# A change to a kernel

A Trainium2 kernel in raw Bass. Each change is traced through the code before it is run; then its result is given, and at the end why.

## The inputs

From the reference program:

~~~python
kernel_name = 'mk_lm_tower_d4_tok_ids256_r4_a9d2ee'
~~~

The reference program's inputs, by name, type and shape:

~~~text
x: int32 [16, 256]
L0_tok_emb: float32 [50257, 64]
L0_tok_W: float32 [64, 64, 9]
L0_tok_b: float32 [64]
L0_attn_Wq: float32 [64, 64]
L0_attn_Wkv: float32 [128, 64]
L0_attn_Wproj: float32 [64, 64]
L0_attn_bproj: float32 [64]
L0_ffn_route_id: int32 [64]
L0_ffn_Wi: float32 [128, 64]
L0_ffn_bi: float32 [128]
L0_ffn_Wr: float32 [2, 16, 128, 128]
L0_ffn_br: float32 [2, 16, 128]
L0_ffn_Ws: float32 [2, 1, 128, 128]
L0_ffn_bs: float32 [2, 1, 128]
L0_ffn_Wo: float32 [64, 128]
L0_ffn_bo: float32 [64]
L1_attn_Wq: float32 [64, 64]
L1_attn_bq: float32 [64]
L1_attn_Wk: float32 [64, 64]
L1_attn_bk: float32 [64]
L1_attn_Wv: float32 [64, 64]
L1_attn_bv: float32 [64]
L1_attn_Wl: float32 [64, 64]
L1_attn_bl: float32 [64]
L1_attn_gamma: float32 [64]
L1_attn_beta: float32 [64]
L1_ffn_gamma: float32 [64]
L1_ffn_beta: float32 [64]
L1_ffn_Wr: float32 [64, 8]
L1_ffn_br: float32 [8]
L1_ffn_W1: float32 [8, 64, 128]
L1_ffn_b1: float32 [8, 128]
L1_ffn_W2: float32 [8, 128, 64]
L1_ffn_b2: float32 [8, 64]
L2_attn_W_Q: float32 [256, 64]
L2_attn_W_K: float32 [64, 64]
L2_attn_W_V: float32 [64, 64]
L2_attn_wq: float32 [4, 64]
L2_attn_wk: float32 [64]
L2_attn_wv: float32 [64]
L2_attn_Wg0: float32 [64, 128]
L2_attn_bg0: float32 [64]
L2_attn_Wg1: float32 [64, 128]
L2_attn_bg1: float32 [64]
L2_attn_Wout: float32 [64, 128]
L2_attn_bout: float32 [64]
L2_ffn_router_w: float32 [8, 64]
L2_ffn_w1: float32 [8, 64, 64]
L2_ffn_b1: float32 [8, 64]
L2_ffn_w2: float32 [8, 64, 64]
L2_ffn_b2: float32 [8, 64]
L3_attn_h0: float32 [64, 64, 1]
L3_attn_numerators: float32 [2, 64, 64, 8]
L3_attn_denumerator: float32 [64, 64, 8]
L3_ffn_attention_mask: float32 [8, 1, 1, 1024]
L3_ffn_wr: float32 [64, 1]
L3_ffn_br: float32 [1]
L3_ffn_w1: float32 [64, 256]
L3_ffn_b1: float32 [256]
L3_ffn_w2: float32 [256, 64]
L3_ffn_b2: float32 [64]
~~~

## The kernel

This version passes the check below. Parts that the changes do not touch are left out, as marked.

~~~python
from contextlib import ExitStack
import concourse.bass as bass
from concourse import mybir
F32 = mybir.dt.float32
BF16 = mybir.dt.bfloat16
I32 = mybir.dt.int32
ALU = mybir.AluOpType
ACT = mybir.ActivationFunctionType
AX = mybir.AxisListType.X
P = 128
B, T, D = 16, 256, 64
CHUNKS = B // 2
U = T // P
G4 = 2 * U
CW = G4 * D
W = 4
ITERS = CHUNKS // W
# ... lines 18 to 23 left out
def bcast(ap, axis, n):
    ap = ap.unsqueeze(axis)
    shape = list(ap.shape)
    shape[axis] = n
    return ap.broadcast_to(shape)
# ... lines 29 to 42 left out
def staircase(engine, stages, depth, then=None):
    def one_round(it, ahead):
        for n in range(W - 1, W - 1 + depth):
            staircase_step(stages, it, n)
            if ahead and n >= depth:
                staircase_step(stages, it + 1, n - depth)
            if then:
                then(it, ahead, n)
# ... lines 51 to 57 left out
        nc.tensor.transpose(bank[:, 0:P], C["ident"], C["ident"])
# ... lines 59 to 65 left out
class NormBuffers:
    def __init__(self, nc, ctx, prefix):
        def buf(name, shape):
            return ctx.enter_context(nc.sbuf_tensor(f"{prefix}_{name}", shape, F32))
        n = W * G4
        self.st = buf("halves", [P, n, 6])
        self.gap, self.mean, self.var, self.rstd = (buf(x, [P, n]) for x in ("gap", "mean", "var", "rstd"))
        self.xc, self.xn = buf("xc", [P, W, G4, D]), buf("xn", [P, W, G4, D])
class Norm:
    def __init__(self, nc, prefix, buffers):
        self.S = semaphores(nc, prefix, NORM_SEMAPHORES)
        self.st, self.gap, self.mean, self.var, self.rstd, self.xc, self.xn = (
            buffers.st, buffers.gap, buffers.mean, buffers.var, buffers.rstd, buffers.xc, buffers.xn)
        self.prepared, self.centre_only = False, False
        self.gain, self.eps = 1.0, EPS
def norm_stats(nc, v, S, x_of, N, it):
    for w in range(W):
        for g in range(G4):
            ins = nc.vector.bn_stats(N.st[:, w * G4 + g, :], x_of(w)[:, g, :])
    ins.then_inc(S["norm_halves"], 1)
    v.wait_ge(S["norm_halves"], it + 1)
    mean_e, mean_o, m2_e, m2_o = (N.st[:, :, k] for k in (1, 4, 2, 5))
    nc.vector.tensor_tensor(N.gap[:], mean_e, mean_o, ALU.subtract).then_inc(S["norm_sums"], 1)
    nc.vector.tensor_tensor(N.mean[:], mean_e, mean_o, ALU.add).then_inc(S["norm_sums"], 1)
    nc.vector.tensor_tensor(N.var[:], m2_e, m2_o, ALU.add).then_inc(S["norm_sums"], 1)
    v.wait_ge(S["norm_sums"], it * 3 + 3)
    nc.vector.tensor_tensor(N.gap[:], N.gap[:], N.gap[:], ALU.mult).then_inc(S["norm_scaled"], 1)
    nc.vector.tensor_scalar(N.mean[:], N.mean[:], 0.5, None, ALU.mult).then_inc(S["norm_scaled"], 1)
    nc.vector.tensor_scalar(N.var[:], N.var[:], N.gain / D, N.eps, ALU.mult, ALU.add).then_inc(S["norm_scaled"], 1)
    v.wait_ge(S["norm_scaled"], it * 3 + 3)
    nc.vector.scalar_tensor_tensor(N.var[:], N.gap[:], N.gain * 0.25, N.var[:], ALU.mult, ALU.add).then_inc(S["norm_var"], 1)
def norm_rstd(nc, pool, S, C, N, it):
    pool.wait_ge(S["norm_var"], it + 1)
    nc.gpsimd.tensor_tensor(N.rstd[:], N.var[:], C.minus_half[:], ALU.pow).then_inc(S["norm_rstd"], 1)
def norm_centre(nc, v, S, x_of, N, xc):
    for w in range(W):
        nc.vector.tensor_tensor(xc[:, w], x_of(w), bcast(N.mean[:, w * G4:(w + 1) * G4], 2, D), ALU.subtract)\
            .then_inc(S["norm_centred"], 1)
def norm_apply(nc, v, S, x_of, N, xc, xn, it):
    norm_centre(nc, v, S, x_of, N, xc)
    for w in range(W):
        v.wait_ge(S["norm_centred"], it * W + w + 1)
        v.wait_ge(S["norm_rstd"], it + 1)
        nc.vector.tensor_tensor(xn[:, w], xc[:, w], bcast(N.rstd[:, w * G4:(w + 1) * G4], 2, D), ALU.mult)\
            .then_inc(S["normed"], 1)
def prepare_next(nc, v, H, C, stats, apply):
    N, x_of = C.next_norm, lambda w: groups(chunk_of(H, 0, w))
    N.prepared = True
# ... lines 114 to 121 left out
def token_convolution(nc, H, PS, C, dram):
    with ExitStack() as ctx:
        S = semaphores(nc, "tok",
                        "const ids windows_read winT_low winT_high winT_ps0 winT_ps1 winT2_low winT2_high "
                        "tailT yT_ps yT y_ps h_new")
        sb = lambda name, shape, dt=F32: ctx.enter_context(nc.sbuf_tensor(name, shape, dt))
# ... lines 128 to 132 left out
        yT = sb("tok_yT", [P, W, U * P])
# ... lines 134 to 162 left out
        def _(pe):
            ident = C["ident"]
            pe.wait_ge(C.sem("base"), C.count("base"))
# ... lines 166 to 197 left out
                nc.tensor.matmul(PS[w][:, 1, 0:U * P], w_tail, tailT[:, w], start=False, stop=True).then_inc(S["yT_ps"], 1)
            def turn_y(c):
                w = c % W
                pe.wait_ge(S["yT"], c + 1)
                for u in range(U):
                    at = slice(u * P, (u + 1) * P)
                    ins = nc.tensor.transpose(PS[w][:, 0, at], yT[:, w, at], ident)
                ins.then_inc(S["y_ps"], 1)
# ... lines 206 to 223 left out
            v.wait_ge(C.sem("base"), C.count("base"))
# ... lines 225 to 240 left out
def linear_attention(nc, H, PS, C, dram):
    with ExitStack() as ctx:
        S = semaphores(nc, "lin",
                        "ones qk_ps neg expneg qk ctx_ps cm attn_ps den inv aT proj_ps proj h_new xT_ps xT v_ps "
                        "v1")
        sb = lambda name, shape, dt=F32: ctx.enter_context(nc.sbuf_tensor("lin_" + name, shape, dt))
        N, xc, xn = C.norm, C.norm.xc, C.norm.xn
        S.update(N.S)
        xT = sb("xT", [P, W, U, P])
# ... lines 250 to 257 left out
        hx = lambda it: (lambda w: groups(chunk_of(H, it, w)))
# ... lines 259 to 313 left out
                nc.vector.tensor_tensor(x, x, groups(num[:, w]), ALU.add).then_inc(S["h_new"], 1)
# ... lines 315 to 343 left out
        def _(pe):
            ident = C["ident"]
            pe.wait_ge(C.sem("base"), C.count("base"))
            pe.wait_ge(C.sem("early"), C.count("early"))
            def turn_x(it, w):
                pe.wait_ge(S["normed"], it * W + w + 1)
                if later(it):
                    pe.wait_ge(S["h_new"], it * W + (w + 1 - W))
                for u in range(U):
                    ins = nc.tensor.transpose(PS[w][:, 0, u * P:(u + 1) * P],
                                              xn[:, w, 2 * u:2 * u + 2, :].rearrange("p g f -> p (g f)"), ident)
                ins.then_inc(S["xT_ps"], 1)
# ... lines 356 to 392 left out
SEGS = 2 * T // SEG
RW = 2 * HID + 2
class Experts:
    def __init__(self, nc, ctx, dram):
        self.nc, self.dram = nc, dram
        self.route = ctx.enter_context(nc.sbuf_tensor("rff_route", [1, CHUNKS * SEGS], I32))
# ... lines 399 to 402 left out
        self.bias = ctx.enter_context(nc.sbuf_tensor("rff_bias", [P, CHUNKS, 2, SEGS], F32))
# ... lines 404 to 422 left out
def routed_ffn(nc, H, PS, C, dram):
    with ExitStack() as ctx:
        S = semaphores(nc, "rff",
                        "h_new z0_ps z1_ps z0 z1 o_ps xT_ps xT hid_ps h0 h1 h2 oT_ps oT")
        sb = lambda name, shape, dt=F32: ctx.enter_context(nc.sbuf_tensor("rff_" + name, shape, dt))
        N, xc, xn = C.norm, C.norm.xc, C.norm.xn
        S.update(N.S)
        bias = C.experts.bias
        xT = sb("xT", [P, W, U * P])
# ... lines 432 to 435 left out
        hx = lambda it: (lambda w: groups(chunk_of(H, it, w)))
# ... lines 437 to 451 left out
        def _(v):
# ... lines 453 to 455 left out
            def normalise(it):
                norm_stats(nc, v, S, hx(it), N, it)
                norm_apply(nc, v, S, hx(it), N, xc, xn, it)
            def one_round(it, ahead):
                for l in range(2):
                    for w in range(W):
                        v.wait_ge(C.experts.added[it * W + w], 2)
                        v.wait_ge(S["z0_ps"] if l == 0 else S["z1_ps"], it * W + w + 1)
                        z = hT[l + 1][:, w].rearrange("p (j n) -> p j n", n=SEG)
                        nc.vector.tensor_tensor(z, PS[w][:, l, :].rearrange("p (j n) -> p j n", n=SEG),
                                                bcast(bias[:, it * W + w, l, :], 2, SEG), ALU.add)\
                            .then_inc(S["z0"] if l == 0 else S["z1"], 1)
                    if l == 0 and ahead:
                        normalise(it + 1)
                    elif l == 0:
                        prepare_next(nc, v, H, C, True, True)
                for w in range(W):
                    v.wait_ge(S["o_ps"], it * W + w + 1)
                    x = hx(it)(w)
                    nc.vector.tensor_tensor(x, x, groups(PS[w][:, 1, 0:CW]), ALU.add).then_inc(S["h_new"], 1)
                v.wait_ge(S["h_new"], it * W + W)
# ... lines 477 to 481 left out
        def _(act):
            act.wait_ge(C.sem("early"), C.count("early"))
            with act.Fori(0, ITERS) as it:
# ... lines 485 to 487 left out
                for w in range(W):
                    act.wait_ge(S["hid_ps"], (it * W + w) * 2 + 2)
                    nc.scalar.activation(hT[0][:, w].rearrange("p (h n) -> p h n", h=2), PS[w][:, :, 0:T], ACT.Relu,
                                         bias=C["rff_bi"]).then_inc(S["h0"], 1)
# ... lines 492 to 502 left out
        def _(pe):
            ident = C["ident"]
            first = C["rff_wi"]
# ... lines 506 to 539 left out
                    pe.wait_ge(C.sem("base"), C.count("base"))
# ... lines 541 to 545 left out
def batchnorm_attention(nc, H, PS, C, dram):
    with ExitStack() as ctx:
        S = semaphores(nc, "bna",
                        "zeros h_plus_x bn_var bn_rstd v_ps v score_ps top bound probT_ps probT_low inv out_ps "
                        "scaled attn FT no_sum lower_sum halves aggregated sum1_ps sum1_moved sum2 sum2_ps spread_ps "
                        "bn_mean bn_gap bn_spread bn_gain centred y_ps h_new xT_ps xT qk_ps qk prob probT_high aT_ps aT attnT_ps y")
        sb = lambda name, shape, dt=F32: ctx.enter_context(nc.sbuf_tensor("bna_" + name, shape, dt))
        N, xc, xn = C.norm, C.norm.xc, C.norm.xn
        S.update(N.S)
        xT = sb("xT", [P, W, U * P])
# ... lines 556 to 566 left out
        junk = sb("junk", [P, CHUNKS * T])
# ... lines 568 to 570 left out
        both = sb("both", [P, 2])
# ... lines 572 to 574 left out
        hx = lambda it: (lambda w: groups(chunk_of(H, it, w)))
# ... lines 576 to 583 left out
        def _(pool):
            nc.gpsimd.memset(q[:], 0.0).then_inc(S["zeros"], 1)
            nc.gpsimd.memset(v[:], 0.0).then_inc(S["zeros"], 1)
            def add_x(it):
                for w in range(W):
                    pool.wait_ge(S["normed"], it * W + w + 1)
                    x = hx(it)(w)
                    nc.gpsimd.tensor_tensor(x, x, xn[:, w], ALU.add).then_inc(S["h_plus_x"], 1)
# ... lines 592 to 601 left out
        def _(vec):
# ... lines 603 to 633 left out
            def channel_sums(it, w):
# ... lines 635 to 639 left out
                nc.vector.tensor_scalar(junk[lower, bass.ds(it * (W * T) + w * T, T)], of[lower, :], 0.0,
                                        running[:, bass.ds(c, 1)], ALU.add, ALU.add,
                                        accum_out=running[:, bass.ds(c + 1, 1)]).then_inc(S["lower_sum"], 1)
# ... lines 643 to 658 left out
            nc.vector.tensor_scalar(junk[upper, :], FT[upper, :], 0.0, total2[upper, :], ALU.add, ALU.add,
                                    accum_out=total1[upper, :]).then_inc(S["sum2"], 1)
# ... lines 661 to 689 left out
                nc.vector.tensor_tensor(H[:, at], H[:, at], y_banks[c % 3], ALU.add).then_inc(S["h_new"], 1)
# ... lines 691 to 697 left out
        def _(act):
# ... lines 699 to 703 left out
            def add_bqk(it, w):
                act.wait_ge(S["qk_ps"], it * W + w + 1)
                for half in range(2):
                    rows = slice(half * D, (half + 1) * D)
                    nc.scalar.activation(q[rows, w, half, :], PS[w][rows, 0, 0:T], ACT.Identity,
                                         bias=C["bna_bq"][rows, :])
                nc.scalar.activation(kT[:, w], PS[w][:, 0, T:2 * T], ACT.Identity, bias=C["bna_bk"])\
                    .then_inc(S["qk"], 1)
            def exponentials(it, w):
                act.wait_ge(S["bound"], it * W + w + 1)
                for s in range(4):
                    ins = nc.scalar.activation(prob[:, w, s, :], PS[w][:, s // 2, (s % 2) * T:(s % 2 + 1) * T],
                                               ACT.Exp, bias=top[:, w, s:s + 1], scale=1.0 / D,
                                               accum_out=total[:, w, s:s + 1])
# ... lines 718 to 738 left out
        def _(pe):
            ident = C["ident"]
            pe.wait_ge(C.sem("base"), C.count("base"))
            pe.wait_ge(C.sem("early"), C.count("early"))
            def turn_x(it, w):
                pe.wait_ge(S["normed"], it * W + w + 1)
                if later(it):
                    pe.wait_ge(S["FT"], it * W + (w + 1 - W))
                for u in range(U):
                    ins = nc.tensor.transpose(PS[w][:, 0, u * P:(u + 1) * P],
                                              xn[:, w, 2 * u:2 * u + 2, :].rearrange("p g f -> p (g f)"), ident)
                ins.then_inc(S["xT_ps"], 1)
# ... lines 751 to 785 left out
            def output(it, w):
                pe.wait_ge(S["aT"], it * W + w + 1)
                for u in range(U):
                    ins = nc.tensor.matmul(PS[w][:, 1, u * P:(u + 1) * P], aT[:, w, u * P:(u + 1) * P], C["bna_wl"],
                                           start=True, stop=True)
                ins.then_inc(S["out_ps"], 1)
# ... lines 792 to 832 left out
PAIR = 2 * T
# ... lines 834 to 838 left out
        self.logit, self.d, self.eq, self.first, self.rest, self.second, self.w = (
            sb("gate_" + x, wide) for x in ("logit", "d", "eq", "first", "rest", "second", "w"))
GATE_STEPS = 18
class Gating:
    def __init__(self, nc, v, S, prio, t):
        self.nc, self.v, self.S, self.t = nc, v, S, t
# ... lines 845 to 848 left out
    def first(self, it, ps, br):
# ... lines 850 to 881 left out
def gelu_moe(nc, H, PS, C, dram, pre, hid, again):
    per = P // hid
    SL = E8 // per
    plan = AHEAD[hid]
    with ExitStack() as ctx:
        S = semaphores(nc, pre,
                       "y_ps h_plus_x h_new gw_read yT b2_split b2 logit_ps exp gate parts parts_zero identb "
                       "gT_ps gT gelu gate_ps gw sel xT_ps xT hid_ps")
        sb = lambda name, shape, dt=F32: ctx.enter_context(nc.sbuf_tensor(f"{pre}_{name}", shape, dt))
        N, xc, xn = C.norm, C.norm.xc, C.norm.xn
        S.update(N.S)
        xT = sb("xT", [P, CHUNKS * T])
# ... lines 894 to 902 left out
        yT = sb("yT", [P, 2, PAIR])
        block = ctx.enter_context(nc.Block())
        hx = lambda it: (lambda w: groups(chunk_of(H, it, w)))
# ... lines 906 to 911 left out
        lane = lambda half, n=D: slice(half * D, half * D + n)
# ... lines 913 to 920 left out
        def _(pool):
            nc.gpsimd.memset(parts[:], 0.0).then_inc(S["parts_zero"], 1)
            def add_x(it):
                for w in range(W):
                    pool.wait_ge(S["normed"], it * W + w + 1)
                    x = hx(it)(w)
                    nc.gpsimd.tensor_tensor(x, x, xn[:, w], ALU.add).then_inc(S["h_plus_x"], 1)
# ... lines 928 to 934 left out
        def _(v):
# ... lines 936 to 959 left out
            def ahead(it, i):
# ... lines 961 to 979 left out
                nc.vector.tensor_tensor(x, x, y_bank[pair % 2], ALU.add).then_inc(S["h_new"], 1)
            v.wait_ge(C.sem(pre), C.count(pre))
            split(S["b2_split"], 0, C[pre + "_b2"], [b2b[:, k, :] for k in range(PARTS)], b2r)
            nc.vector.tensor_copy(identb[:], C["ident"]).then_inc(S["identb"], 1)
# ... lines 984 to 1031 left out
        def _(act):
            b1 = C[pre + "_b1"]
            def copy_x(it, k):
                act.wait_ge(S["xT_ps"], it * 2 + k + 1)
                out, x_bank = pair_of(xT, it * 2 + k), opening_bank if (it, k) == (0, 1) else ahead_bank
                if again:
                    ins = nc.scalar.activation(out, x_bank, ACT.Identity, bias=C[pre + "_beta"],
                                               scale=C[pre + "_gamma"])
# ... lines 1040 to 1074 left out
        def _(pe):
            ident = C["ident"]
            w1 = C[pre + "_w1"].rearrange("p (s n) -> p s n", s=SL)
            w2 = C[pre + "_w2"].rearrange("p (s f) -> p s f", s=SL)
            def turn_x(it, k):
                for w in (2 * k, 2 * k + 1):
                    pe.wait_ge(S["normed"], it * W + w + 1)
                    if it and k:
                        pe.wait_ge(S["xT"], it * 2 + 1)
                    for u in range(U):
                        at = (w % 2 * U + u) * P
                        ins = nc.tensor.transpose((opening_bank if (it, k) == (0, 1) else ahead_bank)[:, at:at + P],
                                                  xn[:, w, 2 * u:2 * u + 2, :].rearrange("p g f -> p (g f)"), ident)
                ins.then_inc(S["xT_ps"], 1)
# ... lines 1089 to 1104 left out
            def hidden(i):
                pair, s = steps[i]
                for half in range(2):
                    n = 2 * i + half
                    if n >= 3:
                        pe.wait_ge(S["gelu"], n - 2)
                    nc.tensor.matmul(hid_bank[n % 3], w1[lane(half), s, :], pair_of(xT, pair)[lane(half)],
                                     start=True, stop=True).then_inc(S["hid_ps"], 1)
# ... lines 1113 to 1120 left out
            def output(i):
                pair, s = steps[i]
                y = [y_bank[pair % 2][lane(half)] for half in range(2)]
                if s == 0:
                    if pair >= 2:
                        pe.wait_ge(S["h_new"], pair - 1)
                    for k in range(PARTS):
                        for half in range(2):
                            nc.tensor.matmul(y[half], b2b[lane(half, PW), k, :], pair_of(gT, pair)[lane(half, PW)],
                                             start=(k == 0), stop=False)
                for half in range(2):
                    pe.wait_ge(S["gw"], 2 * i + half + 1)
                    ins = nc.tensor.matmul(y[half], w2[:, s, :], gw[:, i % 2, half, :], start=False, stop=(s == SL - 1))
                ins.then_inc(S["gw_read"], 1)
# ... lines 1135 to 1140 left out
            pe.wait_ge(C.sem("base"), C.count("base"))
# ... lines 1142 to 1195 left out
def window_attention(nc, H, PS, C, dram):
    with ExitStack() as ctx:
        S = semaphores(nc, "win",
                        "zeros kv_ms kv_rms ms rms roped v pv_ps0 pv_ps1 tables masks mixed_ps mixed squares kv_sums square_sums kv_rmsed rmsed "
                        "rope_terms qT_ps qT score_ps top shifted prob probT_ps probT inv O0 O1 "
                        "back_terms0 back_terms1 turned0 turned1 OT_ps OT y_ps biased h_new xT_ps xT kv_ps kv q_ps kT_ps kT")
        sb = lambda name, shape, dt=F32: ctx.enter_context(nc.sbuf_tensor("win_" + name, shape, dt))
        N, xc, xn = C.norm, C.norm.xc, C.norm.xn
        S.update(N.S)
        xT = sb("xT", [P, W, T])
# ... lines 1206 to 1293 left out
        def _(vec):
# ... lines 1295 to 1304 left out
            nc.vector.tensor_copy(identb[:], C["ident"]).then_inc(S["masks"], 1)
# ... lines 1306 to 1348 left out
            def row_tops(c):
# ... lines 1350 to 1355 left out
                nc.vector.tensor_tensor(e[:, c % 2].rearrange("p (h b) k -> p h b k", h=2), s, bcast(t, 3, SPAN),
                                        ALU.subtract).then_inc(S["shifted"], 1)
            def scale_rows(c, half):
# ... lines 1359 to 1364 left out
                nc.vector.tensor_tensor(O[:, c % 2, :, half].rearrange("p (i g) f -> p i g f", i=2), o[:, :, :, 0:D],
                                        bcast(r, 3, D), ALU.mult).then_inc(S["O0"] if half == 0 else S["O1"], 1)
            def add_output(c):
                vec.wait_ge(S["y_ps"], 2 * c + 2)
                vec.wait_ge(S["biased"], c + 1)
                x = H[:, c * CW:(c + 1) * CW].rearrange("p (u h f) -> p u h f", u=U, h=2)
                nc.vector.tensor_tensor(x, x, PS[c % W][:, :, 0:U * D].rearrange("p h (u f) -> p u h f", u=U), ALU.add)\
                    .then_inc(S["h_new"], 1)
            def normalise(c):
                w = c - W
                if w < 0:
                    return
                at = slice(w * G4, (w + 1) * G4)
                vec.wait_ge(S["xT_ps"], w + 1)
                nc.vector.tensor_tensor(xc[:, w], x_of(c), bcast(N.mean[:, at], 2, D), ALU.subtract)\
                    .then_inc(S["norm_centred"], 1)
                vec.wait_ge(S["norm_centred"], c + 1)
                vec.wait_ge(S["norm_rstd"], 2)
                nc.vector.tensor_tensor(xn[:, w], xc[:, w], bcast(N.rstd[:, at], 2, D), ALU.mult)\
                    .then_inc(S["normed"], 1)
            def then(n):
                if n == 62:
                    norm_stats(nc, vec, S, lambda w: x_of(W + w), N, 1)
                if n == 588:
                    vec.wait_ge(S["h_new"], W)
                    vec.wait_ge(S["xT_ps"], CHUNKS)
# ... lines 1391 to 1398 left out
            vec.wait_ge(S["h_new"], CHUNKS)
        @block.scalar
        def _(act):
            act.wait_ge(C.sem("win"), C.count("win"))
            act.wait_ge(S["zeros"], 5)
            def copy_xT(c):
                act.wait_ge(S["xT_ps"], c + 1)
                nc.scalar.copy(xT[:, c % W], PS[c % W][:, 0, 0:T]).then_inc(S["xT"], 1)
# ... lines 1407 to 1420 left out
            def copy_qT(c):
                act.wait_ge(S["qT_ps"], c + 1)
                act.wait_ge(S["tables"], 3)
                for j in range(HEADS):
                    ins = nc.scalar.activation(
                        qT[:, c % 2, :, j, :].rearrange("p (u b) q -> p u b q", u=U),
                        PS[c % W][:, :, j * P:(j + 1) * P].rearrange("p u (b q) -> p u b q", q=BLK), ACT.Copy,
                        scale=wqk[:, j:j + 1])
# ... lines 1429 to 1445 left out
        def _(pe):
            ident = C["ident"]
            wq, wkv = C["win_qkv"][:, 0:HEADS * D], C["win_qkv"][:, HEADS * D:]
            pe.wait_ge(C.sem("win"), C.count("win"))
            def turn_x(c):
                w = c % W
                pe.wait_ge(S["normed"], c + 1)
                if c == 3:
                    pe.wait_ge(S["mixed"], 2)
                if c >= W:
                    pe.wait_ge(S["h_new"], c - W + 1)
                for u in range(U):
                    ins = nc.tensor.transpose(PS[w][:, 0, u * P:(u + 1) * P],
                                              xn[:, w, 2 * u:2 * u + 2, :].rearrange("p g f -> p (g f)"), ident)
                ins.then_inc(S["xT_ps"], 1)
            def keys_values(c):
                w = c % W
                pe.wait_ge(S["xT"], c + 1)
# ... lines 1464 to 1545 left out
            def output(c):
                w = c % W
                pe.wait_ge(S["OT"], c + 1)
                for u in range(U):
                    for j in range(HEADS):
                        for half in range(2):
                            ins = nc.tensor.matmul(PS[w][:, half, u * D:(u + 1) * D], OT[rows[half], c % 2, u, j].rearrange("p b q -> p (b q)"),
                                                   mixed[rows[half], j, :], start=(j == 0), stop=(j == HEADS - 1))
                            if u == 1 and j == HEADS - 1:
                                ins.then_inc(S["y_ps"], 1)
            def then(n):
# ... lines 1557 to 1564 left out
                if n == 560:
                    pe.wait_ge(S["h_new"], W + 1)
# ... lines 1567 to 1580 left out
PAIRS = D // 2
# ... lines 1582 to 1590 left out
class Denominators:
    def __init__(self, nc, ctx, work, dram):
# ... lines 1593 to 1596 left out
        sem = lambda name: ctx.enter_context(nc.semaphore("den_" + name))
        self.loaded, self.made, self.moved, self.power, self.inverted, self.ready = (
            sem(x) for x in ("loaded", "made", "moved", "power", "inverted", "ready"))
# ... lines 1600 to 1605 left out
    def transform(self, pe, C, s, to):
        if s == 0:
            pe.wait_ge(C.sem("coef"), C.count("coef"))
# ... lines 1609 to 1628 left out
        at = self.inv[:, s, k * P:(k + 1) * P]
        v.wait_ge(self.power, s + 1)
        self.nc.vector.reciprocal(at, at).then_inc(self.inverted, 1)
    def scale(self, v, s):
        v.wait_ge(self.inverted, 4 * s + 4)
        self.nc.vector.tensor_tensor(self.of(s), self.of(s), bcast(self.inv[:, s], 1, 2), ALU.mult).then_inc(self.ready, 1)
# ... lines 1635 to 1642 left out
def rational_convolution(nc, H, PS, C, dram):
    with ExitStack() as ctx:
        S = semaphores(nc, "rat",
                        "zeros coef_ps terms ht xf_ps xf nyq nyq_done hf_ps bias hf_re hf_im ends prod_ps prod_even "
                        "prod_odd prodT_ps x1 Y out_ps h_new")
        sb = lambda name, shape, dt=F32: ctx.enter_context(nc.sbuf_tensor("rat_" + name, shape, dt))
        N, xc, xn = C.norm, C.norm.xc, C.norm.xn
# ... lines 1650 to 1656 left out
        at = [D * D]
# ... lines 1658 to 1667 left out
        bias = sb("bias", [P, PAIRS])
# ... lines 1669 to 1675 left out
        def _(pool):
# ... lines 1677 to 1679 left out
            def ratio(s):
# ... lines 1681 to 1683 left out
                nc.gpsimd.tensor_tensor(to[:, 1], of[:, 0, 1], of[:, 1, 0], ALU.subtract).then_inc(S["ht"], 1)
# ... lines 1685 to 1693 left out
        def _(v):
            v.wait_ge(C.sem("rat"), C.count("rat"))
# ... lines 1696 to 1698 left out
            def at_nyquist():
# ... lines 1700 to 1704 left out
                for a in range(2):
                    nc.vector.tensor_reduce(nyq[:, a], nyq_terms[:, a], AX, ALU.add).then_inc(S["nyq"], 1)
# ... lines 1707 to 1725 left out
            def normalise(c):
                w = c - W
                at = slice(w * G4, (w + 1) * G4)
                v.wait_ge(S["xf_ps"], w + 1)
                nc.vector.tensor_tensor(xc[:, w], x_of(c), bcast(N.mean[:, at], 2, D), ALU.subtract)\
                    .then_inc(S["norm_centred"], 1)
                v.wait_ge(S["norm_centred"], c + 1)
                v.wait_ge(S["norm_rstd"], 2)
                nc.vector.tensor_tensor(xn[:, w], xc[:, w], bcast(N.rstd[:, at], 2, D), ALU.mult)\
                    .then_inc(S["normed"], 1)
# ... lines 1736 to 1744 left out
            for g in range(PAIRS // 2):
# ... lines 1746 to 1748 left out
                nc.vector.tensor_tensor(bias[:, two], im[:, :, 1, 0], level[:, two], ALU.add).then_inc(S["bias"], 1)
# ... lines 1750 to 1772 left out
            for k in range(2 * U):
# ... lines 1774 to 1776 left out
                nc.vector.tensor_tensor(x, x, banks[4 + k].rearrange("p (j h c) -> p h c j", h=2, c=CHUNKS), ALU.add)\
                    .then_inc(S["h_new"], 1)
        @block.scalar
        def _(act):
            act.wait_ge(C.sem("rat"), C.count("rat"))
# ... lines 1782 to 1790 left out
            for g in range(PAIRS // 2):
# ... lines 1792 to 1796 left out
                act.wait_ge(S["bias"], g + 1)
# ... lines 1798 to 1814 left out
        def _(pe):
            ident = C["ident"]
# ... lines 1817 to 1820 left out
            pe.wait_ge(C.sem("base"), C.count("base"))
            pe.wait_ge(C.sem("rat"), C.count("rat"))
# ... lines 1823 to 1830 left out
            def forward(c):
                pe.wait_ge(S["normed"], c + 1)
# ... lines 1833 to 1862 left out
            for l in range(LT):
# ... lines 1864 to 1867 left out
                cols = slice(l % 8 * D, (l % 8 + 1) * D)
# ... lines 1869 to 1881 left out
            for g in range(PAIRS // 2):
                if g >= 4:
                    pe.wait_ge(S["Y"], g - 3)
                for k in range(4):
                    m, c = 2 * g + k // 2, k % 2
                    ins = nc.tensor.transpose(banks[g % 4][:, k * P:(k + 1) * P], prod[:, c * PAIRS + m, :], ident)
                ins.then_inc(S["prodT_ps"], 1)
            for k in range(2 * U):
                u, nh = k // 2, k % 2
                pe.wait_ge(S["Y"], (nh + 1) * PAIRS // 4)
                for t in range(2):
                    for c in range(2):
                        ins = nc.tensor.matmul(banks[4 + k], back[:, t, c, u, :], Y[:, t, c, nh * 512:(nh + 1) * 512],
                                               start=(t + c == 0), stop=(t + c == 2))
                ins.then_inc(S["out_ps"], 1)
# ... lines 1897 to 1916 stand in the diff
        ys = sb("ys", [P, W, G4, D])
        block = ctx.enter_context(nc.Block())
        hx = lambda it: (lambda w: groups(chunk_of(H, it, w)))
        @block.sync
        def _(sp):
            ov = C.out.rearrange("(h c) (u p) f -> u h p c f", h=2, u=U)
            hv = H[:].rearrange("p (c u h f) -> p u h c f", c=CHUNKS, u=U, h=2)
            for r in range(ITERS):
                sp.wait_ge(S["h_new"], (r + 1) * W)
                for u in range(U):
                    for half in range(2):
                        c = slice(r * W, (r + 1) * W)
                        sp.dma_start(ov[u, half][:, c], hv[:, u, half, c]).then_inc(S["stored"], 16)
            sp.wait_ge(S["stored"], 16 * U * 2 * ITERS)
        @block.gpsimd
        def _(pool):
            def add_x(it):
                for w in range(W):
# ... lines 1935 to 1984 stand in the diff
                    s = bcast(scale[:, w].rearrange("p (h u) -> p u h", h=2), 3, D)
                    g4 = lambda ap: ap.rearrange("p (u h) f -> p u h f", u=U)
                    nc.vector.tensor_tensor(g4(ys[:, w]), g4(groups(PS[w][:, 1, 0:CW])), s, ALU.mult).then_inc(S["ys"], 1)
                for w in range(W):
                    v.wait_ge(S["ys"], it * W + w + 1)
# ... lines 1990 to 2071 stand in the diff
    def both(w):
        z = np.zeros((2, D, 2, w.shape[1]), w.dtype)
        z[0, :, 0], z[1, :, 1] = w, w
        return z.reshape(2 * D, 2 * w.shape[1])
    def each(w):
        z = np.zeros((2, D, 2, w.shape[1]), w.dtype)
        z[0, :, 0], z[1, :, 1] = w, w
        return z.reshape(2 * D, 2 * w.shape[1])
    def column(b):
        return np.concatenate([b] * (P // b.shape[0]))[:, None]
    def rows(b):
        return np.repeat(b.reshape(1, -1), P, axis=0)
    groups_ = {}
    c = groups_["base"] = {}
    c["ident"] = np.eye(P, dtype=f32)
    taps = x["L0_tok_W"].transpose(2, 1, 0).reshape(KS * D, D)
    main = taps[:KC * P].reshape(KC, P, D).transpose(1, 0, 2).reshape(P, KC * D)
# ... lines 2089 to 2096 left out
    c["rff_shared"] = x["L0_ffn_Ws"][:, 0].transpose(2, 0, 1).reshape(P, 2 * P)
# ... lines 2098 to 2104 left out
    c["bna_halves"] = np.concatenate([lower + upper, upper, lower - upper], axis=1).astype(f32)
# ... lines 2106 to 2109 left out
    c["prio"] = rows(np.arange(E8, 0, -1, dtype=f32))
# ... lines 2111 to 2114 left out
    for pre, hid, w1, b1, w2, b2, router, br in (
        ("m1", 128, x["L1_ffn_W1"], x["L1_ffn_b1"], x["L1_ffn_W2"], x["L1_ffn_b2"], x["L1_ffn_Wr"], x["L1_ffn_br"]),
        ("m2", 64, x["L2_ffn_w1"], x["L2_ffn_b1"], x["L2_ffn_w2"], x["L2_ffn_b2"], x["L2_ffn_router_w"].T,
         np.zeros(E8, f32)),
    ):
# ... lines 2120 to 2172 left out
    slot = np.arange(LT)
    freq = np.stack([2 * slot, 2 * slot + 1])
    time = np.arange(T)
# ... lines 2176 to 2181 left out
    c["rat_dft"] = forward.reshape(U, P, -1).transpose(1, 0, 2).reshape(P, -1).astype(f32)
    c["rat_back"] = inverse.reshape(U, P, 2, 2, LT).transpose(4, 2, 3, 0, 1).reshape(P, -1).astype(f32)
    half_inverse = 2 * inverse[:, 0]
    odd = np.einsum("tcl,tdk->lcdk", half_inverse, forward[:, 1])
    c["rat_sine"] = np.concatenate([np.zeros((1, LT)), odd[1:, 1, 0]]).astype(f32)
    c["rat_cosine"] = np.concatenate([odd[:, 0, 1], odd[:, 0, 0, :1]], axis=1).astype(f32)
    c["rat_bend"] = rows(odd[0, 1, 1]).astype(f32)
    den = np.concatenate([np.ones((D, D, 1), f32), x["L3_attn_denumerator"]], axis=2)
    num = np.concatenate([np.zeros((D, D, 1), f32), x["L3_attn_numerators"][0]], axis=2)
    tap = 2 * dt * np.arange(TAPS)[:, None] * slot
    quads = lambda parts: np.concatenate([np.concatenate([p, np.zeros((QUAD - len(p), p.shape[1]), p.dtype)])
                                          for p in parts])
    spectrum = quads([np.cos(tap), -np.sin(tap)] * 2).astype(f32)
    def pairs(a):
        return a.reshape(D, PAIRS, 2, -1).transpose(2, 0, 1, 3).reshape(P, -1)
    c["rat_a"], c["rat_b"] = pairs(den), pairs(num)
    c["rat_h0"] = pairs(x["L3_attn_h0"].reshape(D, D, 1))
    c["rat_signs"] = rows((-1.0) ** np.arange(TAPS)).astype(f32)
    groups_["coef"] = {"rat_spectrum": spectrum}
    c = groups_["dep"] = {}
    c["dep_w1"] = np.concatenate([each(x["L3_ffn_w1"][:, s * P:(s + 1) * P]) for s in range(SLABS)], axis=1)
    c["dep_wr"] = each(np.repeat(x["L3_ffn_wr"], P, axis=1))
    c["dep_w2"] = x["L3_ffn_w2"].reshape(SLABS, P, D).transpose(1, 0, 2).reshape(P, SLABS * D)
    c["dep_b1"] = x["L3_ffn_b1"].reshape(SLABS, P).T
# ... lines 2206 to 2212 stand in the diff
        for name, a in columns.items():
            if a.shape[0] < P:
                a = np.concatenate([a, np.zeros((P - a.shape[0], a.shape[1]), a.dtype)])
            columns[name] = a
            where[name] = (at, a.shape[1])
            at += a.shape[1]
        arrays["w_" + group] = np.ascontiguousarray(np.concatenate(list(columns.values()), axis=1))
        layout[group] = (at, where)
    ids = x["x"].reshape(2, CHUNKS, U, P)
    arrays["ids"] = np.ascontiguousarray(ids.transpose(3, 1, 2, 0).reshape(P, CHUNKS * G4))
    emb = x["L0_tok_emb"]
    arrays["emb"] = np.concatenate([emb[:1]] * (KS // 2) + [emb] + [emb[-1:]] * (KS // 2))
    weights = x["L0_ffn_Wr"].transpose(1, 3, 0, 2).reshape(EXPERTS * P, 2 * HID)
    biases = x["L0_ffn_br"].transpose(1, 2, 0).reshape(EXPERTS * P, 2)
    arrays["routed"] = np.concatenate([weights, biases], axis=1)
    route = x["L0_ffn_route_id"].astype(np.int32).reshape(2, CHUNKS, SEGS // 2)
    arrays["route"] = np.ascontiguousarray(route.transpose(1, 0, 2).reshape(1, -1))
    coef = lambda a: a.transpose(2, 1, 0).reshape(a.shape[2], D * D)
# ... lines 2231 to 2233 left out
class Packed:
    def __init__(self, nc, ctx, layout, dram):
        self.where, self.dram, self.tensors, self.rest, self.sems = layout, dram, {}, {}, {}
# ... lines 2237 to 2242 left out
        for group, (width, _) in layout.items():
            if group not in SLOT:
                self.tensors[group] = ctx.enter_context(nc.sbuf_tensor(f"w_{group}", [P, width], F32))[:]
            self.sems[group] = ctx.enter_context(nc.semaphore(f"loaded_{group}"))
    def load(self, sp, group):
        sp.dma_start(self.tensors[group], self.dram["w_" + group]).then_inc(self.sems[group], 16)
    def __getitem__(self, name):
        for group, (_, columns) in self.where.items():
# ... lines 2251 to 2254 left out
    def sem(self, group):
        return self.sems[group]
    def count(self, group):
        return 16
def tower(nc, dram, layout, out):
    with ExitStack() as ctx:
        H = ctx.enter_context(nc.sbuf_tensor("H", [P, CHUNKS * CW], F32))
        PS = [ctx.enter_context(nc.psum_tensor(f"PS{w}", [P, 2, 512], F32)) for w in range(W)]
# ... lines 2263 to 2320 left out
~~~

## The check

Each version is built for the chip and then run in the instruction-level simulator with its race detector on. The run must end, and the outputs must be finite and agree with the reference within bounds. A version can fail by a data race, a semaphore race, a deadlock, NaN or inf, wrong values, a read of memory that it has not written, or a refusal by the build. The simulator fills memory that was never written with NaN and refuses most reads of bytes that still belong to an earlier tile.

## Change 1, to the kernel above

~~~diff
--- before.py
+++ after.py
@@ -1897,20 +1897,20 @@
 TAKEN = T // 2 - 1
 HID3 = 4 * D
 SLABS = HID3 // P
+ROWS = 32
 def depth_ffn(nc, H, PS, C, dram):
     with ExitStack() as ctx:
         S = semaphores(nc, "dep",
-                        "stored h_plus_x wb own wn compared rank taken scale y_ps ys h_new xT_ps xT wb_ps hid0_ps "
-                        "hid1_ps hid0 hid1 yT_ps yT")
+                        "stored h_plus_x wb wn_ps wn compared taken scale y_ps ys h_new xT_ps xT wb_ps hid_ps "
+                        "hid yT_ps yT")
         sb = lambda name, shape, dt=F32: ctx.enter_context(nc.sbuf_tensor("dep_" + name, shape, dt))
         N, xc, xn = C.norm, C.norm.xc, C.norm.xn
         S.update(N.S)
         xT = sb("xT", [P, W, T])
         wb = sb("wb", [P, W, 2 * U, P])
-        own = sb("own", [P, W, 2 * U, P])
         wn = sb("wn", [P, W, 2 * U])
-        junk = sb("junk", [P, 2, 2, T])
-        larger, equal = sb("larger", [P, W, 2 * U]), sb("equal", [P, W, 2 * U])
+        junk = sb("junk", [P, 2, T])
+        rank = sb("rank", [P, W, 2 * U])
         scale = sb("scale", [P, W, 2 * U])
         hid = sb("hid", [P, W, SLABS, 2 * T])
         yT = sb("yT", [P, W, T])
@@ -1935,50 +1935,51 @@
                     pool.wait_ge(S["normed"], it * W + w + 1)
                     x = hx(it)(w)
                     nc.gpsimd.tensor_tensor(x, x, xn[:, w], ALU.add).then_inc(S["h_plus_x"], 1)
-            norm_rstd(nc, pool, S, C, N, 0)
-            with pool.Fori(0, ITERS - 1) as it:
+            for it in range(ITERS):
+                norm_rstd(nc, pool, S, C, N, it)
                 add_x(it)
-                norm_rstd(nc, pool, S, C, N, it + 1)
-            add_x(ITERS - 1)
         @block.vector
         def _(v):
             v.wait_ge(C.sem("dep"), C.count("dep"))
-            before = C["dep_before"].rearrange("p (u n) -> p u n", u=U)
-            def one_round(it, ahead):
-                if ahead:
-                    norm_stats(nc, v, S, hx(it + 1), N, it + 1)
+            floor = C["dep_floor"].rearrange("p (u n) -> p u n", u=U)
+            def normalise(it):
                 for w in range(W):
-                    v.wait_ge(S["wb"], it * W + w + 1)
-                    nc.vector.tensor_tensor(own[:, w], wb[:, w], bcast(C["ident"], 1, 2 * U), ALU.mult)\
-                        .then_inc(S["own"], 1)
+                    v.wait_ge(S["norm_centred"], it * W + w + 1)
+                    v.wait_ge(S["norm_rstd"], it + 1)
+                    if it:
+                        v.wait_ge(S["h_plus_x"], w + 1)
+                        v.wait_ge(S["xT_ps"], w + 1)
+                    nc.vector.tensor_tensor(xn[:, w], xc[:, w], bcast(N.rstd[:, w * G4:(w + 1) * G4], 2, D), ALU.mult)\
+                        .then_inc(S["normed"], 1)
+            def rank_tokens(it, w):
+                n = it * W + w
+                v.wait_ge(S["wn_ps"], n + 1)
+                nc.vector.tensor_copy(wn[:, w], PS[w][:, 1, T:T + 2 * U * ROWS].rearrange("p (k r) -> p k r", r=ROWS)[:, :, 0])\
+                    .then_inc(S["wn"], 1)
+                v.wait_ge(S["wn"], n + 1)
+                for half in range(2):
+                    for u in range(U):
+                        k = half * U + u
+                        all_w = wb[:, w, half * U:(half + 1) * U, :].rearrange("p u q -> p (u q)")
+                        if 4 * n + k >= 2:
+                            v.wait_ge(S["compared"], 4 * n + k - 1)
+                        nc.vector.scalar_tensor_tensor(junk[:, k % 2], all_w, wn[:, w, k:k + 1], floor[:, u, :],
+                                                       ALU.subtract, ALU.is_gt,
+                                                       accum_out=rank[:, w, k:k + 1]).then_inc(S["compared"], 1)
+            norm_stats(nc, v, S, hx(0), N, 0)
+            norm_centre(nc, v, S, hx(0), N, xc)
+            normalise(0)
+            norm_stats(nc, v, S, hx(1), N, 1)
+            norm_centre(nc, v, S, hx(1), N, xc)
+            for it in range(ITERS):
                 for w in range(W):
-                    v.wait_ge(S["own"], it * W + w + 1)
-                    nc.vector.tensor_reduce(wn[:, w], own[:, w], AX, ALU.add).then_inc(S["wn"], 1)
-                for w in range(W):
-                    v.wait_ge(S["wn"], it * W + w + 1)
-                    for half in range(2):
-                        for u in range(U):
-                            k = half * U + u
-                            all_w = wb[:, w, half * U:(half + 1) * U, :].rearrange("p u q -> p (u q)")
-                            if 4 * w + k >= 2:
-                                v.wait_ge(S["compared"], it * (4 * W) + 4 * w + k - 1)
-                            nc.vector.tensor_scalar(junk[:, k % 2, 0], all_w, wn[:, w, k:k + 1], 0.0, ALU.is_gt, ALU.add,
-                                                    accum_out=larger[:, w, k:k + 1])
-                            some = slice(0, (u + 1) * P)
-                            nc.vector.scalar_tensor_tensor(junk[:, k % 2, 1, some], all_w[:, some],
-                                                           wn[:, w, k:k + 1], before[:, u, some],
-                                                           ALU.is_equal, ALU.mult,
-                                                           accum_out=equal[:, w, k:k + 1]).then_inc(S["compared"], 1)
-                v.wait_ge(S["compared"], it * (4 * W) + 4 * W)
-                nc.vector.tensor_tensor(larger[:], larger[:], equal[:], ALU.add).then_inc(S["rank"], 1)
-                v.wait_ge(S["rank"], it + 1)
-                nc.vector.tensor_scalar(scale[:], larger[:], float(TAKEN), None, ALU.is_lt).then_inc(S["taken"], 1)
+                    if it == 0 and w == 2:
+                        normalise(1)
+                    rank_tokens(it, w)
+                v.wait_ge(S["compared"], (it + 1) * 4 * W)
+                nc.vector.tensor_scalar(scale[:], rank[:], float(TAKEN), None, ALU.is_lt).then_inc(S["taken"], 1)
                 v.wait_ge(S["taken"], it + 1)
                 nc.vector.tensor_tensor(scale[:], scale[:], wn[:], ALU.mult).then_inc(S["scale"], 1)
-                if ahead:
-                    v.wait_ge(S["h_plus_x"], it * W + W)
-                    v.wait_ge(S["xT_ps"], it * W + W)
-                    norm_apply(nc, v, S, hx(it + 1), N, xc, xn, it + 1)
                 v.wait_ge(S["scale"], it + 1)
                 for w in range(W):
                     v.wait_ge(S["y_ps"], it * W + w + 1)
@@ -1990,82 +1991,101 @@
                     v.wait_ge(S["h_plus_x"], it * W + w + 1)
                     x = hx(it)(w)
                     nc.vector.tensor_tensor(x, x, ys[:, w], ALU.add).then_inc(S["h_new"], 1)
-                v.wait_ge(S["h_new"], it * W + W)
-            norm_stats(nc, v, S, hx(0), N, 0)
-            norm_apply(nc, v, S, hx(0), N, xc, xn, 0)
-            with v.Fori(0, ITERS - 1) as it:
-                one_round(it, True)
-            one_round(ITERS - 1, False)
+            v.wait_ge(S["h_new"], CHUNKS)
         @block.scalar
         def _(act):
             act.wait_ge(C.sem("dep"), C.count("dep"))
-            with act.Fori(0, ITERS) as it:
+            def gelus(it, w):
+                for s in range(SLABS):
+                    act.wait_ge(S["hid_ps"], (it * W + w + 1) * SLABS)
+                    nc.scalar.activation(hid[:, w, s, :].rearrange("p (h t) -> p h t", h=2),
+                                         PS[w][:, :, s * T:(s + 1) * T], ACT.Gelu_apprx_tanh,
+                                         bias=C["dep_b1"][:, s:s + 1]).then_inc(S["hid"], 1)
+            def copy_yT(it, w):
+                act.wait_ge(S["yT_ps"], it * W + w + 1)
+                nc.scalar.activation(yT[:, w], PS[w][:, 0, 0:T], ACT.Identity, bias=C["dep_b2"]).then_inc(S["yT"], 1)
+            for it in range(ITERS):
                 for w in range(W):
                     act.wait_ge(S["xT_ps"], it * W + w + 1)
                     nc.scalar.copy(xT[:, w], PS[w][:, 0, 0:T]).then_inc(S["xT"], 1)
                 for w in range(W):
                     act.wait_ge(S["wb_ps"], it * W + w + 1)
-                    nc.scalar.activation(wb[:, w].rearrange("p k q -> p (k q)"), PS[w][:, 1, :], ACT.Identity,
+                    if it:
+                        act.wait_ge(S["compared"], 4 * w + 4)
+                    nc.scalar.activation(wb[:, w].rearrange("p (h u) q -> p h (u q)", h=2), PS[w][:, :, 0:T], ACT.Identity,
                                          bias=C["dep_br"]).then_inc(S["wb"], 1)
                 for w in range(W):
-                    for s in range(SLABS):
-                        act.wait_ge(S["hid0_ps"] if s == 0 else S["hid1_ps"], it * W + w + 1)
-                        nc.scalar.activation(hid[:, w, s, :], PS[w][:, s, :], ACT.Gelu_apprx_tanh,
-                                             bias=C["dep_b1"][:, s:s + 1]).then_inc(S["hid0"] if s == 0 else S["hid1"], 1)
-                for w in range(W):
-                    act.wait_ge(S["yT_ps"], it * W + w + 1)
-                    nc.scalar.activation(yT[:, w], PS[w][:, 0, 0:T], ACT.Identity, bias=C["dep_b2"])\
-                        .then_inc(S["yT"], 1)
+                    gelus(it, w)
+                    if w >= 2:
+                        copy_yT(it, w - 2)
+                for w in range(W - 2, W):
+                    copy_yT(it, w)
         @block.tensor
         def _(pe):
             ident = C["ident"]
             w1 = C["dep_w1"].rearrange("p (s h n) -> p s h n", s=SLABS, h=2)
             w2 = C["dep_w2"].rearrange("p (s f) -> p s f", s=SLABS)
             wr = C["dep_wr"].rearrange("p (h n) -> p h n", h=2)
+            lane = lambda half: slice(half * D, (half + 1) * D)
             rouse(nc, C, PS[3][:, 1, :], 36)
+            pe.wait_ge(C.sem("base"), C.count("base"))
             pe.wait_ge(C.sem("dep"), C.count("dep"))
-            def one_round(it, first):
+            def turn_x(it, w):
+                pe.wait_ge(S["normed"], it * W + w + 1)
+                for u in range(U):
+                    ins = nc.tensor.transpose(PS[w][:, 0, u * P:(u + 1) * P],
+                                              xn[:, w, 2 * u:2 * u + 2, :].rearrange("p g f -> p (g f)"), ident)
+                ins.then_inc(S["xT_ps"], 1)
+            def route(it, w):
+                pe.wait_ge(S["xT"], it * W + w + 1)
+                if it:
+                    pe.wait_ge(S["ys"], (it - 1) * W + w + 1)
+                for half in range(2):
+                    ins = nc.tensor.matmul(PS[w][:, half, 0:T], wr[lane(half), half, :], xT[lane(half), w],
+                                           start=True, stop=True)
+                ins.then_inc(S["wb_ps"], 1)
+            def turn_weights(it, w):
+                pe.wait_ge(S["wb"], it * W + w + 1)
+                for k in range(2 * U):
+                    ins = nc.tensor.transpose(PS[w][:, 1, T + k * ROWS:T + (k + 1) * ROWS], wb[0:ROWS, w, k, :],
+                                              ident[0:ROWS, 0:ROWS])
+                ins.then_inc(S["wn_ps"], 1)
+            def hidden(it, w):
+                pe.wait_ge(S["wn"], it * W + w + 1)
+                for s in range(SLABS):
+                    for half in range(2):
+                        ins = nc.tensor.matmul(PS[w][:, half, s * T:(s + 1) * T], w1[lane(half), s, half, :],
+                                               xT[lane(half), w], start=True, stop=True)
+                    ins.then_inc(S["hid_ps"], 1)
+            def output(it, w):
+                pe.wait_ge(S["hid"], (it * W + w + 1) * SLABS)
+                for half in range(2):
+                    for s in range(SLABS):
+                        ins = nc.tensor.matmul(PS[w][lane(half), 0, 0:T], w2[:, s, :],
+                                               hid[:, w, s, half * T:(half + 1) * T], start=(s == 0),
+                                               stop=(s == SLABS - 1))
+                ins.then_inc(S["yT_ps"], 1)
+            def turn_y(it, w):
+                pe.wait_ge(S["yT"], it * W + w + 1)
+                for u in range(U):
+                    at = slice(u * P, (u + 1) * P)
+                    ins = nc.tensor.transpose(PS[w][:, 1, at], yT[:, w, at], ident)
+                ins.then_inc(S["y_ps"], 1)
+            for it in range(ITERS):
                 for w in range(W):
-                    pe.wait_ge(S["normed"], it * W + w + 1)
-                    for u in range(U):
-                        ins = nc.tensor.transpose(PS[w][:, 0, u * P:(u + 1) * P],
-                                                  xn[:, w, 2 * u:2 * u + 2, :].rearrange("p g f -> p (g f)"), ident)
-                    ins.then_inc(S["xT_ps"], 1)
+                    turn_x(it, w)
+                for w in range(W + 2):
+                    if w < W:
+                        route(it, w)
+                    if 1 <= w <= W:
+                        turn_weights(it, w - 1)
+                    if w >= 2:
+                        hidden(it, w - 2)
                 for w in range(W):
-                    pe.wait_ge(S["xT"], it * W + w + 1)
-                    if not first:
-                        pe.wait_ge(S["ys"], (it - 1) * W + w + 1)
-                    for half in range(2):
-                        ins = nc.tensor.matmul(PS[w][:, 1, half * T:(half + 1) * T], wr[:, half, :], xT[:, w],
-                                               start=True, stop=True)
-                    ins.then_inc(S["wb_ps"], 1)
-                for w in range(W):
-                    for s in range(SLABS):
-                        if s == 1:
-                            pe.wait_ge(S["wb"], it * W + w + 1)
-                        for half in range(2):
-                            ins = nc.tensor.matmul(PS[w][:, s, half * T:(half + 1) * T], w1[:, s, half, :], xT[:, w],
-                                                   start=True, stop=True)
-                        ins.then_inc(S["hid0_ps"] if s == 0 else S["hid1_ps"], 1)
-                for w in range(W):
-                    pe.wait_ge(S["hid0"], it * W + w + 1)
-                    pe.wait_ge(S["hid1"], it * W + w + 1)
-                    for half in range(2):
-                        for s in range(SLABS):
-                            ins = nc.tensor.matmul(PS[w][half * D:(half + 1) * D, 0, 0:T], w2[:, s, :],
-                                                   hid[:, w, s, half * T:(half + 1) * T], start=(s == 0),
-                                                   stop=(s == SLABS - 1))
-                    ins.then_inc(S["yT_ps"], 1)
-                for w in range(W):
-                    pe.wait_ge(C.sem("base"), C.count("base"))
-                    pe.wait_ge(S["yT"], it * W + w + 1)
-                    for u in range(U):
-                        at = slice(u * P, (u + 1) * P)
-                        ins = nc.tensor.transpose(PS[w][:, 1, at], yT[:, w, at], ident)
-                    ins.then_inc(S["y_ps"], 1)
-            one_round(0, True)
-            with pe.Fori(1, ITERS) as it:
-                one_round(it, False)
+                    output(it, w)
+                    if w >= 1:
+                        turn_y(it, w - 1)
+                turn_y(it, W - 1)
 def lay_out(np, x):
     f32 = np.float32
     x = {k: np.asarray(v) for k, v in x.items()}
@@ -2206,7 +2226,8 @@
     c["dep_b2"] = column(x["L3_ffn_b2"])
     c["dep_br"] = rows(x["L3_ffn_br"])
     token = np.arange(P)[:, None, None] + P * np.arange(U)[None, :, None]
-    c["dep_before"] = (np.arange(T)[None, None, :] < token).astype(f32).reshape(P, U * T)
+    floor = np.where(np.arange(T)[None, None, :] < token, -np.finfo(f32).tiny, 0.0)
+    c["dep_floor"] = floor.astype(f32).reshape(P, U * T)
     arrays, layout = {}, {}
     for group, columns in groups_.items():
         at, where = 0, {}
~~~

### Trace

1. The diff in order.
 - Setup: `ROWS = 32`; semaphores `own`, `rank`, `hid0/1` go, `wn_ps`, `hid_ps` and `hid` come; `own`, `larger`, `equal` go, `rank` [P,4,4] comes, `junk` halves.
 - Pool: Python loop of `norm_rstd(it)`, `add_x(it)`.
 - Vector: both `norm_stats`/`norm_centre` pairs move forward; `normalise(1)` sits before `rank_tokens(0, 2)`; rank is one fused compare against `floor`.
 - Scalar: `wb` reads both banks, columns 0:T; gelus read both banks per slab; `copy_yT` lags by two.
 - Tensor: half-height matmuls, new `turn_weights`, staggered `hidden`, `output`, `turn_y`.
 - Host: `dep_before` becomes `dep_floor`, same size.

2. Trip counts: CHUNKS = 8, W = 4, ITERS = 2, U = 2, T = 256, SLABS = 2. Every loop is now Python, so `it` is 0 or 1 and each `if it` means round 1. SBUF shrinks.

3. Does the early normalisation overwrite live data? `norm_stats(…, 1)` writes `N.var`, which Pool reads in `norm_rstd(0)`; `normalise(0)` has already waited `norm_rstd` >= 1. `N.mean` was read by `norm_centre(0)`, covered by `norm_centred` >= 4. `norm_centre(1)` rewrites `xc`, read by `normalise(0)`; between them stand waits on `norm_halves` >= 2 and later counts. The Trainium skill gives VectorE a strict FIFO queue, and its drain starts the next operation after the pipe empties, so those increments come after the multiplies. `N.rstd` is rewritten by `norm_rstd(1)` only after `add_x(0)` waited `normed` >= 4, which follows the four multiplies that read it.

4. Does `normalise(1)` race on `xn`? For w = 0 it waits `h_plus_x` >= 1 and `xT_ps` >= 1; for w = 3, 4 and 4. Those are the Pool add and the transposes of that same slot. `norm_centred` >= 5..8 is reached by `norm_centre(1)`. `add_x(1)` then waits `normed` >= 5..8, so H chunks 4 to 7 change only after being read. Closed.

5. Can `normalise(1)` block Vector for ever? It needs `norm_rstd` >= 2: Pool does `norm_rstd(0)`, `add_x(0)` (normed 4, already issued), then needs `norm_var` >= 2, also issued earlier. `xT_ps` needs only `normed`. No cycle there. Tensor interleaves route 0, route 1, turn 0, route 2, turn 1, hidden 0; hidden 0 needs `wn` >= 1, which needs `wn_ps` >= 1, already issued. Hidden 3 needs `wn` >= 4, after `normalise(1)`. Scalar order gelu 0, 1, 2, copy 0, gelu 3, copy 1..3 meets Tensor order output 0, 1, turn_y 0, output 2, turn_y 1, and so on; gelu 2 and 3 need only the hiddens, all issued before the outputs. No cycle.

6. PSUM banks of slot w. `turn_x` writes bank 0; Scalar copies it; `route` waits `xT` and writes both banks, 0:256. Scalar reads both into `wb`. `turn_weights` waits `wb`, then writes bank 1, 256:384. Vector reads that after `wn_ps`. `hidden` waits `wn`, and through `turn_weights` the queue has also waited `wb`, so overwriting both banks is safe. Gelus wait `hid_ps` >= 2(n+1), both slabs, so no Scalar read meets a slab write of that slot. `output` waits `hid` >= 2(n+1) and writes bank 0; `copy_yT` reads it; `turn_y` waits `yT` and writes bank 1. Vector reads bank 1 into `ys`.

7. Does round 1 collide? `turn_x(1, w)` writes bank 0, whose last reader `copy_yT(0, w)` was awaited by `turn_y(0, w)` earlier on the Tensor queue. Vector may still read bank 1, a different bank. `route(1, w)` waits `ys` >= w + 1 before touching bank 1. Closed.

8. Different row tiles in one bank? The half-1 matmuls use partitions 64 to 127 and go only to bank 1; half 0 goes only to bank 0. `turn_weights` uses rows 0 to 31 in bank 1, but `wb` separates it from `route` and `wn` from `hidden`. `output` and `turn_y` use all rows, after `hid` and `yT`. The Trainium skill's warning about two row tiles in one bank and quadrant is not met.

9. Accumulation: only `output` leaves a group open, s = 0 then s = 1, with halves on partitions 0:64 and 64:128. These are different quadrants, so one `start` does not clear the other. Every other group starts and stops in one matmul.

10. SBUF reuse in round 1. `wb[:, w]` waits `compared` >= 4w + 4, the last compare of slot w, itself after `wn_ps`, so the Tensor read is done too. `hid`, `xT` and `yT` rewrites each wait a later Tensor increment; the skill says matmuls complete in program order. `wn`, `rank`, `scale` and `ys` follow Vector waits on `scale`, `taken`, `ys` and later `wn`. The dropped per-round `h_new` wait leaves the `ys` rewrite behind many later Vector waits.

11. Junk and compare counts: n = 0, k = 2 waits 1; n = 3, k = 3 waits 14; n = 7, k = 3 waits 30. The final wait is 32, and 8 × 4 increments give 32.

12. Values of the half matmuls. `each` places the half's weights in rows `half*D` and block `half`, so dropping the other lane drops only zeros. `xT` partitions are half × 64 + f, matching `lane(half)`. `hid[:, w, s]` keeps the (h t) layout that `output` slices.

13. Is `wn` the right score? `wr` repeats one column 128 times, so every row of `wb` holds the same scores. Transposing `wb[0:32, w, k, :]` gives out[p, r] = score of token p; column r = 0 is taken at stride 32, all within the 128 written columns. Shapes [32,128] and identity [32,32] agree with output [128,32].

14. Does the fused compare rank alike? For a token with q before it, floor is the negative smallest normal, so a tie gives 0 > -tiny, counted; a strictly smaller score is not, barring a subnormal gap. At or after, floor is 0, so ties and the token itself are excluded. That equals larger plus earlier-equal. `accum_out` on this instruction was summed the same way for `equal`; row 0 and row p must agree bitwise, which identical stationary columns give.

15. New reads have writers: `dep_floor` arrives with the `dep` group, awaited by Vector; `ident` is awaited under `base`. Left-out lines might use `dep_before` or a module name `ROWS`; no printed line does.

16. Weighing: the riskiest access is `hidden` overwriting both banks of slot w while Scalar and Vector still use it, and `pe.wait_ge(S["wn"], it * W + w + 1)` behind the `wb` wait closes it. The fused compare's accumulation is the remaining small doubt. The forecast is a pass.

Verdict before the run: it passes the check (chance of passing: 85 in 100).

### Result

The version passed the check. It also gave the right result on a Trainium2 chip.

## Why change 1 passed

A near version failed with a data race:

~~~text
PsumBankConflict: PSUM bank conflict (core 0): Activation READ(PS1) and the earlier PE WRITE(PS1) both use PSUM bank 2, partitions 0-31, and nothing orders them: the earlier instruction is PE instruction #2931 and engine Activation is only synchronized with PE instructions through #2930.
Prior Instruction I-9445 :  PE Matmult out=[dt.float32@PS1_set+256:[[1024, 128], [1, 256]]] in=[dt.float32@dep_xT_set+256:[[1024, 64], [1, 256]], dt.float32@w_slot0_set+256:[[2658, 64], [1, 128]]] start_tensor_calc=True stop_tensor_calc=True tile_size=(64, 128) tile_position=(0, 0) 
[cut]
~~~

From that version to this one:

~~~diff
--- before.py
+++ after.py
@@ -1998,5 +1998,5 @@
             def gelus(it, w):
                 for s in range(SLABS):
-                    act.wait_ge(S["hid_ps"], (it * W + w) * SLABS + s + 1)
+                    act.wait_ge(S["hid_ps"], (it * W + w + 1) * SLABS)
                     nc.scalar.activation(hid[:, w, s, :].rearrange("p (h t) -> p h t", h=2),
                                          PS[w][:, :, s * T:(s + 1) * T], ACT.Gelu_apprx_tanh,
~~~

The easiest place to break is between `hidden` and `gelus`. In `hidden`, each slab writes both banks of slot w: `PS[w][:, half, s * T:(s + 1) * T]`. The Gelu of one slab also reads both banks, `PS[w][:, :, s * T:(s + 1) * T]`. So slab 1's matmuls touch the banks that the Gelu of slab 0 reads, at other columns.

The line that keeps it right is `act.wait_ge(S["hid_ps"], (it * W + w + 1) * SLABS)`. For it = 0, w = 1 it asks for 4, both slabs. The near version asked for `(it * W + w) * SLABS + s + 1`, which is 3 for slab 0.

The message fits that difference. The PE write goes to `PS1_set+256` with 256 columns on 128 partitions, and its operands take 64 rows from position (0, 0): slab 1, half 0, slot 1. Activation was ordered only through #2930, one before #2931; by the code, #2930 is likely slab 0's half-1 matmul, which carries the increment. The Activation read is then likely the Gelu of slab 0.

The rule comes from the message and the Trainium skill's PSUM page: two engines in one bank and quadrant collide even at disjoint columns. Later PE writes to slot w's banks are held by `pe.wait_ge(S["hid"], (it * W + w + 1) * SLABS)` in `output`. The near version was not run on a chip as far as shown.

The trace in hindsight. The forecast was right. Step 6 decided it: "Gelus wait `hid_ps` >= 2(n+1), both slabs". Step 16 named another access as riskiest, `hidden` overwriting the slot; the near version's run broke at the Gelu wait, which step 6 had closed.

Step 3 says "its drain starts the next operation after the pipe empties". The Vector page adds that an operation that is not held starts earlier, so that ground is too strong; the in-order queue and the waits named beside it remain.

The counts in steps 4, 7 and 11 recompute: 5 to 8, w + 1, and 1, 14, 30, 32.

The result settles the doubt in steps 14 and 16 about the fused compare, for the inputs tested. It also settles step 15's remark about left-out lines, which was a guess.

To carry over. When a PSUM layout changes so that the pieces of one loop share banks and quadrants, check that a reader on another engine waits for the last write to the bank, not only for the columns it reads, or that the later writes wait for that reader.
